# First hand-scheduled version of a pre-norm relational GNN layer: grouped five-engine pipeline, relation-1 fast path, and a general path behind a runtime flag

A Trainium2 kernel in raw Bass, reviewed for correctness before it was run.

## The reference

~~~python
import numpy as np
import jax
import jax.numpy as jnp
def _softmax(x, axis=-1):
    return jax.nn.softmax(x, axis=axis)
def _gelu(x):
    return jax.nn.gelu(x, approximate=True)
def _silu(x):
    return jax.nn.silu(x)
def _sigmoid(x):
    return jax.nn.sigmoid(x)
def _layernorm(x, axis=-1, eps=1e-05):
    m = jnp.mean(x, axis=axis, keepdims=True)
    v = jnp.var(x, axis=axis, keepdims=True)
    return (x - m) / jnp.sqrt(v + eps)
def _scatter_add(tgt, idx, src, axis=0):
    return tgt.at[idx].add(src)
def _segment_sum(src, seg, n):
    return jax.ops.segment_sum(src, seg, n)
kernel_name = 'mk_adj_preln_d1_adj_r2_c89a44'
def setup_inputs(seed: int=0):
    np.random.seed(seed)
    _w = jnp.asarray
    def _rec_inputs():
        import jax
        import jax.numpy as jnp
        _gk = jax.random.key(seed)
        x = -0.001547 + 1.001 * jax.random.normal(jax.random.fold_in(_gk, 1), (128, 128, 128), jnp.float32)
        _a = jax.random.bernoulli(jax.random.fold_in(_gk, 2), 0.125, (128, 128, 128))
        _a = jnp.logical_or(_a, jnp.eye(128, dtype=bool))
        adj = _a.astype(jnp.int32)
        _nm = jnp.ones((128, 128), dtype=bool)
        nodemask = jnp.where(_nm, 1.0, 0.0).astype(jnp.float32)
        return (x, adj, nodemask)
    x, adj, nodemask = _rec_inputs()
    def _L0_gnn_setup():
        import jax, jax.numpy as jnp
        import numpy as np
        D_MODEL = 128
        NUM_REL = 40
        def _direction(x, W, Wg, b, bg, adj, rel_ids):
            h = x @ W.T
            g = h @ Wg.T
            vals = (h[:, :, None, :] + b) * jax.nn.sigmoid(g[:, :, None, :] + bg)
            onehot = (adj[..., None] == rel_ids).astype(h.dtype)
            return jnp.einsum('bnmr,bmrd->bnd', onehot, vals)
        key = jax.random.key(seed)
        ks = jax.random.split(key, 16)
        B, N, d = (2, 256, D_MODEL)
        s = 0.02
        inp = {'node': jax.random.normal(ks[0], (B, N, d), dtype=jnp.float32), 'node_mask': jnp.ones((B, N), dtype=jnp.float32), 'adj_mat': jax.random.randint(ks[1], (B, N, N), 0, 41, dtype=jnp.int32), 'W_fwd': jax.random.normal(ks[2], (d, d), dtype=jnp.float32) * s, 'W_bwd': jax.random.normal(ks[3], (d, d), dtype=jnp.float32) * s, 'W_loop': jax.random.normal(ks[4], (d, d), dtype=jnp.float32) * s, 'Wg_fwd': jax.random.normal(ks[5], (d, d), dtype=jnp.float32) * s, 'Wg_bwd': jax.random.normal(ks[6], (d, d), dtype=jnp.float32) * s, 'Wg_loop': jax.random.normal(ks[7], (d, d), dtype=jnp.float32) * s, 'b_fwd': jax.random.normal(ks[8], (NUM_REL - 1, d), dtype=jnp.float32) * s, 'b_bwd': jax.random.normal(ks[9], (NUM_REL - 1, d), dtype=jnp.float32) * s, 'b_loop': jax.random.normal(ks[10], (1, d), dtype=jnp.float32) * s, 'bg_fwd': jax.random.normal(ks[11], (NUM_REL - 1, d), dtype=jnp.float32) * s, 'bg_bwd': jax.random.normal(ks[12], (NUM_REL - 1, d), dtype=jnp.float32) * s, 'bg_loop': jax.random.normal(ks[13], (1, d), dtype=jnp.float32) * s}
        return inp
    _L0_gnn_all = _L0_gnn_setup()
    _L0_gnn_in = {k: v for k, v in _L0_gnn_all.items() if k in ('W_fwd', 'W_bwd', 'W_loop', 'Wg_fwd', 'Wg_bwd', 'Wg_loop', 'b_fwd', 'b_bwd', 'b_loop', 'bg_fwd', 'bg_bwd', 'bg_loop')}
    del _L0_gnn_all
    return {'x': x, 'adj': adj, 'nodemask': nodemask, 'L0_gnn_W_fwd': _L0_gnn_in['W_fwd'], 'L0_gnn_W_bwd': _L0_gnn_in['W_bwd'], 'L0_gnn_W_loop': _L0_gnn_in['W_loop'], 'L0_gnn_Wg_fwd': _L0_gnn_in['Wg_fwd'], 'L0_gnn_Wg_bwd': _L0_gnn_in['Wg_bwd'], 'L0_gnn_Wg_loop': _L0_gnn_in['Wg_loop'], 'L0_gnn_b_fwd': _L0_gnn_in['b_fwd'], 'L0_gnn_b_bwd': _L0_gnn_in['b_bwd'], 'L0_gnn_b_loop': _L0_gnn_in['b_loop'], 'L0_gnn_bg_fwd': _L0_gnn_in['bg_fwd'], 'L0_gnn_bg_bwd': _L0_gnn_in['bg_bwd'], 'L0_gnn_bg_loop': _L0_gnn_in['bg_loop']}
def reference(x, adj, nodemask, L0_gnn_W_fwd, L0_gnn_W_bwd, L0_gnn_W_loop, L0_gnn_Wg_fwd, L0_gnn_Wg_bwd, L0_gnn_Wg_loop, L0_gnn_b_fwd, L0_gnn_b_bwd, L0_gnn_b_loop, L0_gnn_bg_fwd, L0_gnn_bg_bwd, L0_gnn_bg_loop):
    import jax
    import jax.numpy as jnp
    def _L0_gnn_ref(node, node_mask, adj_mat, W_fwd, W_bwd, W_loop, Wg_fwd, Wg_bwd, Wg_loop, b_fwd, b_bwd, b_loop, bg_fwd, bg_bwd, bg_loop):
        import jax, jax.numpy as jnp
        import numpy as np
        D_MODEL = 128
        NUM_REL = 40
        def _direction(x, W, Wg, b, bg, adj, rel_ids):
            h = x @ W.T
            g = h @ Wg.T
            vals = (h[:, :, None, :] + b) * jax.nn.sigmoid(g[:, :, None, :] + bg)
            onehot = (adj[..., None] == rel_ids).astype(h.dtype)
            return jnp.einsum('bnmr,bmrd->bnd', onehot, vals)
        rels = jnp.arange(2, NUM_REL + 1, dtype=adj_mat.dtype)
        rel1 = jnp.array([1], dtype=adj_mat.dtype)
        adj_t = jnp.swapaxes(adj_mat, -1, -2)
        out = _direction(node, W_fwd, Wg_fwd, b_fwd, bg_fwd, adj_mat, rels)
        out = out + _direction(node, W_bwd, Wg_bwd, b_bwd, bg_bwd, adj_t, rels)
        out = out + _direction(node, W_loop, Wg_loop, b_loop, bg_loop, adj_t, rel1)
        return jax.nn.relu(out)
    h = jnp.maximum(_layernorm(x, axis=-1), 0.0)
    x = x + _L0_gnn_ref(h, nodemask, adj, L0_gnn_W_fwd, L0_gnn_W_bwd, L0_gnn_W_loop, L0_gnn_Wg_fwd, L0_gnn_Wg_bwd, L0_gnn_Wg_loop, L0_gnn_b_fwd, L0_gnn_b_bwd, L0_gnn_b_loop, L0_gnn_bg_fwd, L0_gnn_bg_bwd, L0_gnn_bg_loop)
    return x
_drawn_inputs = setup_inputs
def setup_inputs(seed=0):
    import zlib
    import numpy as np
    out = dict(_drawn_inputs(seed))
    spreads = {}
    factors = {'L0_gnn_Wg_loop': 8.0, 'L0_gnn_bg_loop': 8.0}
    for name, (base, spread) in spreads.items():
        noise = np.random.default_rng([zlib.crc32(name.encode()), seed]).standard_normal(out[name].shape)
        drawn = base * np.exp(spread * noise) if base else spread * noise
        out[name] = jnp.asarray(drawn.astype(out[name].dtype))
    for name, factor in factors.items():
        out[name] = (out[name] * factor).astype(out[name].dtype)
    return out
~~~

## The kernel

A first version; none has passed the check yet.

The kernel keeps all 128 graphs in SBUF and pipelines them in groups of four. VectorE, Pool and ScalarE do layer norm, TensorE transposes and multiplies by the folded loop weights, ScalarE applies the sigmoid gate, and VectorE forms messages and masks and adds the residual. Loop biases enter PSUM through a matmul over three bf16 parts, so they keep fp32 accuracy. ScalarE also sums relu(adj - 1) for every chunk, and only a positive total sends all engines into the slower path for relations 2 to 40.

~~~python
from contextlib import ExitStack
import numpy as np
import concourse.bass as bass
from concourse import mybir
FP32, BF16, INT32 = mybir.dt.float32, mybir.dt.bfloat16, mybir.dt.int32
ALU = mybir.AluOpType
ACT = mybir.ActivationFunctionType
AX = mybir.AxisListType
EPS = 1e-5
GROUP = 4
CHUNK = 2
UNROLL = 4
REL_BLOCK = 3
def build(nc, x, adj, W_fwd, W_bwd, W_loop, Wg_fwd, Wg_bwd, Wg_loop,
          b_fwd, b_bwd, b_loop, bg_fwd, bg_bwd, bg_loop, out):
    B, N, D = x.shape
    NREL = b_fwd.shape[0]
    assert N == 128 and D == 128 and B % (GROUP * CHUNK) == 0 and NREL % REL_BLOCK == 0
    GROUPS = B // GROUP
    CHUNKS = GROUPS // CHUNK
    GC = GROUP * D
    CG = GROUP * CHUNK
    CC = CG * D
    STATS, NORM, HT, PROD = 6, 3, 2, 1
    LOOP_FROM = 2
    LOOP_TO = LOOP_FROM + (GROUPS - STATS - LOOP_FROM) // UNROLL * UNROLL
    assert LOOP_TO > LOOP_FROM
    LOAD_AHEAD = 6
    ctx = ExitStack()
    with ctx:
        def sb(name, shape, dt=FP32):
            return ctx.enter_context(nc.sbuf_tensor(name, shape, dt))
        def sem(name):
            return ctx.enter_context(nc.semaphore(name))
        SIDE = max(B * D, 2 * NREL * D + 36 * D)
        x_all = sb("x_all", [128, SIDE])
        adj_all = sb("adj_all", [128, SIDE], INT32)
        xn = sb("xn", [128, 2, GC])
        hT = sb("hT", [128, 2, GC])
        gate = sb("gate", [128, 2, GC])
        vals = sb("vals", [128, 2, GC])
        mask = sb("mask", [128, 2, GROUP * N])
        stats = sb("stats", [128, 2, CG, 6])
        moments = sb("moments", [128, 2, CG, 2])
        var_eps = sb("var_eps", [128, CG])
        rstd = sb("rstd", [128, 2, CG])
        mean_rstd = sb("mean_rstd", [128, CG])
        shift = sb("shift", [128, 2, CG])
        minus_half = sb("minus_half", [128, CG])
        minus_one = sb("minus_one", [128, 1])
        ident = sb("ident", [128, 128])
        ones = sb("ones", [128, 1])
        w_raw = sb("w_raw", [128, 2, 128])
        w_gT = sb("w_gT", [128, 128])
        w_loop = sb("w_loop", [128, 2, D])
        ones_b = sb("ones_b", [128, 128], BF16)
        bias_rows = sb("bias_rows", [128, 2, GC], BF16)
        bias_in = sb("bias_in", [3, 2, D])
        part = [sb(f"part{n}", [3, 2 * D], BF16) for n in range(3)]
        rest = [sb(f"rest{n}", [3, 2 * D]) for n in range(2)]
        mix = [sb(f"mix{n}", [3, 2 * D]) for n in range(2)]
        junk = sb("junk", [128, CC], BF16)
        high = sb("high", [128, CHUNKS])
        high_sum = sb("high_sum", [1, 1])
        flag = sb("flag", [1, 1], INT32)
        bank = [ctx.enter_context(nc.psum_tensor(f"bank{n}", [128, 512], FP32)) for n in range(8)]
        hT_ps, gate_ps, val_ps, agg_ps = bank[0:2], bank[2:4], bank[4:6], bank[6:8]
        x_loaded = [sem(f"x_loaded{n}") for n in range(2)]
        adj_loaded = [sem(f"adj_loaded{n}") for n in range(2)]
        w_loaded = sem("w_loaded")
        bias_loaded = sem("bias_loaded")
        const_ready = sem("const_ready")
        half_ready = sem("half_ready")
        w_turned = sem("w_turned")
        w_copied = sem("w_copied")
        bias_step = sem("bias_step")
        stat_step = sem("stat_step")
        stats_ready = sem("stats_ready")
        coef_step = sem("coef_step")
        coef_ready = sem("coef_ready")
        normed = sem("normed")
        turned = sem("turned")
        hT_ready = sem("hT_ready")
        gate_prod = sem("gate_prod")
        val_prod = sem("val_prod")
        gate_ready = sem("gate_ready")
        vals_ready = sem("vals_ready")
        mask_ready = sem("mask_ready")
        summed = sem("summed")
        out_ready = sem("out_ready")
        stored = sem("stored")
        high_ready = sem("high_ready")
        high_total = sem("high_total")
        flag_step = sem("flag_step")
        flag_ready = sem("flag_ready")
        adj_f32 = adj_all[:, :].bitcast(FP32)
        TABLE = NREL * D
        room = {"x": 0, "a": 0}
        def view(side, cols):
            base = x_all[:, :] if side == "x" else adj_f32
            at = room[side]
            room[side] += cols
            assert room[side] <= SIDE
            return base[:, at:at + cols]
        DIRS = (("fwd", W_fwd, Wg_fwd), ("bwd", W_bwd, Wg_bwd))
        b_tab = [view("x", TABLE) for _ in DIRS]
        bg_tab = [view("a", TABLE) for _ in DIRS]
        RB = REL_BLOCK * D
        g_x, g_xn, g_hT, g_adjf, g_adjT, g_out = (view("x", D) for _ in range(6))
        g_vals = [view("x", RB) for _ in range(2)] + [view("x", D)]
        g_P = view("x", 3 * D)
        b_loop_tab = view("x", D)
        g_W = view("x", 3 * D)
        g_gatein = [view("a", RB) for _ in range(2)] + [view("a", D)]
        g_gate = [view("a", RB) for _ in range(2)] + [view("a", D)]
        g_mask = [view("a", RB) for _ in range(2)] + [view("a", D)]
        g_G = view("a", 3 * D)
        bg_loop_tab = view("a", D)
        g_C = view("a", 3 * D)
        g_wraw = view("a", 4 * D)
        g_wgT = view("a", 2 * D)
        g_adj = sb("g_adj", [128, N], INT32)
        g_stats = sb("g_stats", [128, 6])
        g_moments = sb("g_moments", [128, 2])
        g_var = sb("g_var", [128, 1])
        g_rstd = sb("g_rstd", [128, 1])
        rel_int = sb("rel_int", [128, NREL], INT32)
        rel_id = sb("rel_id", [128, NREL])
        BLOCKS = NREL // REL_BLOCK
        UNITS = 2 * BLOCKS
        tab_loaded = sem("tab_loaded")
        rel_made = sem("rel_made")
        g_setup = sem("g_setup")
        g_w_turned = sem("g_w_turned")
        g_loaded = sem("g_loaded")
        g_stat_step = sem("g_stat_step")
        g_rstd_ready = sem("g_rstd_ready")
        g_normed = sem("g_normed")
        g_turned = sem("g_turned")
        g_hT_ready = sem("g_hT_ready")
        g_prod = sem("g_prod")
        g_PG = sem("g_PG")
        g_in_ready = sem("g_in_ready")
        g_gate_ready = sem("g_gate_ready")
        g_val_step = sem("g_val_step")
        g_vals_ready = sem("g_vals_ready")
        g_summed = sem("g_summed")
        l_in_ready = sem("l_in_ready")
        l_gate_ready = sem("l_gate_ready")
        l_val_step = sem("l_val_step")
        l_vals_ready = sem("l_vals_ready")
        g_out_ready = sem("g_out_ready")
        g_stored = sem("g_stored")
        def live(g):
            return not isinstance(g, int) or 0 <= g < GROUPS
        def late(g, slots=2):
            return not isinstance(g, int) or g >= slots
        def steps(eng, step, first, last):
            for t in range(first, LOOP_FROM):
                step(t, t // CHUNK, t % UNROLL)
            with eng.Fori(LOOP_FROM // CHUNK, (LOOP_TO - UNROLL) // CHUNK + 1, UNROLL // CHUNK) as c:
                for j in range(UNROLL):
                    step(c * CHUNK + j, c + j // CHUNK, (LOOP_FROM + j) % UNROLL)
            for t in range(LOOP_TO, last):
                step(t, t // CHUNK, t % UNROLL)
        def chunk_after(c, phase, ahead):
            return c + (phase % CHUNK + ahead) // CHUNK
        def arrived(eng, loaded, c, phase):
            p = phase // CHUNK % 2
            eng.wait_ge(loaded[p], (c - p) * 8 + 16)
        block = ctx.enter_context(nc.Block())
        @block.sync
        def _(sp):
            def load(c, p):
                if not isinstance(c, int) or c >= 2:
                    sp.wait_ge(x_loaded[p], (c - p) * 8)
                sp.dma_start(x_all_cols(c), x[bass.ds(c * CG, CG), :, :].rearrange("b n d -> n b d")
                             ).then_inc(x_loaded[p], 16)
                if not isinstance(c, int) or c >= 2:
                    sp.wait_ge(adj_loaded[p], (c - p) * 8)
                sp.dma_start(adj_all[:, bass.ds(c * CC, CC)].rearrange("p (b n) -> p b n", b=CG),
                             adj[bass.ds(c * CG, CG), :, :].rearrange("b n m -> n b m")
                             ).then_inc(adj_loaded[p], 16)
            def x_all_cols(c):
                return x_all[:, bass.ds(c * CC, CC)].rearrange("p (b d) -> p b d", b=CG)
            def store(c):
                sp.wait_ge(out_ready, c * CHUNK + CHUNK)
                sp.dma_start(out[bass.ds(c * CG, CG), :, :].rearrange("b n d -> n b d"),
                             x_all_cols(c)).then_inc(stored, 16)
            ahead = min(LOAD_AHEAD, CHUNKS)
            for c in range(ahead):
                load(c, c % 2)
            even = (CHUNKS - ahead) // 2 * 2
            if even:
                with sp.Fori(ahead, ahead + even - 1, 2) as c:
                    for j in range(2):
                        load(c + j, (ahead + j) % 2)
                        store(c + j - ahead)
            for c in range(even, CHUNKS):
                store(c)
            sp.wait_ge(stored, 16 * CHUNKS)
            sp.wait_ge(flag_ready, 1)
            with sp.If(sp.value_load(flag[0:1, 0:1], min_val=0, max_val=1) != 0):
                for d, (b_, bg_) in enumerate(((b_fwd, bg_fwd), (b_bwd, bg_bwd))):
                    sp.dma_start(b_tab[d], b_.rearrange("(o r) d -> o (r d)", o=1).to_broadcast([128, TABLE])
                                 ).then_inc(tab_loaded, 16)
                    sp.dma_start(bg_tab[d], bg_.rearrange("(o r) d -> o (r d)", o=1).to_broadcast([128, TABLE])
                                 ).then_inc(tab_loaded, 16)
                sp.dma_start(b_loop_tab, b_loop.to_broadcast([128, D])).then_inc(tab_loaded, 16)
                sp.dma_start(bg_loop_tab, bg_loop.to_broadcast([128, D])).then_inc(tab_loaded, 16)
                for d, (_, W, Wg) in enumerate(DIRS):
                    sp.dma_start(g_wraw[:, 2 * d * D:2 * d * D + D], W).then_inc(tab_loaded, 16)
                    sp.dma_start(g_wraw[:, 2 * d * D + D:2 * d * D + 2 * D], Wg).then_inc(tab_loaded, 16)
                with sp.Fori(0, B) as b:
                    sp.dma_start(g_x, x[bass.ds(b, 1), :, :].rearrange("o n d -> n (o d)")
                                 ).then_inc(g_loaded, 16)
                    sp.dma_start(g_adj[:, :], adj[bass.ds(b, 1), :, :].rearrange("o n m -> n (o m)")
                                 ).then_inc(g_loaded, 16)
                    sp.wait_ge(g_out_ready, b + 2)
                    sp.dma_start(out[bass.ds(b, 1), :, :].rearrange("o n d -> n (o d)"), g_out
                                 ).then_inc(g_stored, 16)
                    sp.wait_ge(g_stored, b * 16 + 16)
        @block.gpsimd
        def _(pool):
            pool.memset(minus_half[:, :], -0.5).then_inc(half_ready, 1)
            pool.memset(ident[:, :], 0.0).then_inc(const_ready, 1)
            pool.wait_ge(const_ready, 1)
            pool.affine_select(out=ident[:, :], in_=ident[:, :], compare_op=ALU.not_equal, fill=1.0,
                               base=0, pattern=[[-1, 128]], channel_multiplier=1).then_inc(const_ready, 1)
            pool.memset(ones_b[:, :], 1.0).then_inc(const_ready, 1)
            pool.memset(ones[:, :], 1.0).then_inc(const_ready, 1)
            pool.wait_ge(half_ready, 1)
            def coefficients(c, p):
                pool.wait_ge(stats_ready, c + 1)
                if not isinstance(c, int) or c >= 2:
                    pool.wait_ge(normed, c * CHUNK - CHUNK)
                pool.tensor_scalar(var_eps[:, :], moments[:, p, :, 1], 1.0, EPS, ALU.mult, ALU.add
                                   ).then_inc(coef_step, 1)
                pool.wait_ge(coef_step, c * 3 + 1)
                pool.tensor_tensor(rstd[:, p, :], var_eps[:, :], minus_half[:, :], ALU.pow
                                   ).then_inc(coef_step, 1)
                pool.wait_ge(coef_step, c * 3 + 2)
                pool.tensor_tensor(mean_rstd[:, :], moments[:, p, :, 0], rstd[:, p, :], ALU.mult
                                   ).then_inc(coef_step, 1)
                pool.wait_ge(coef_step, c * 3 + 3)
                pool.tensor_scalar(shift[:, p, :], mean_rstd[:, :], -1.0, 0.0, ALU.mult, ALU.add
                                   ).then_inc(coef_ready, 1)
            with_loop = CHUNKS // 2 * 2
            for c in range(2):
                coefficients(c, c)
            with pool.Fori(2, with_loop - 1, 2) as c:
                for j in range(2):
                    coefficients(c + j, j)
            for c in range(with_loop, CHUNKS):
                coefficients(c, c % 2)
            pool.wait_ge(flag_ready, 1)
            with pool.If(pool.value_load(flag[0:1, 0:1], min_val=0, max_val=1) != 0):
                pool.iota(rel_int[:, :], pattern=[[1, NREL]], base=2, channel_multiplier=0
                          ).then_inc(rel_made, 1)
                with pool.Fori(0, B) as b:
                    pool.wait_ge(g_stat_step, b * 3 + 3)
                    pool.tensor_tensor(g_rstd[:, :], g_var[:, :], minus_half[:, 0:1], ALU.pow
                                       ).then_inc(g_rstd_ready, 1)
        @block.scalar
        def _(act):
            act.dma_start(w_raw[:, 0, :], W_loop).then_inc(w_loaded, 16)
            act.dma_start(w_raw[:, 1, :], Wg_loop).then_inc(w_loaded, 16)
            act.dma_start(bias_in[:, 0, :], b_loop.to_broadcast([3, D])).then_inc(bias_loaded, 16)
            act.dma_start(bias_in[:, 1, :], bg_loop.to_broadcast([3, D])).then_inc(bias_loaded, 16)
            def normalise(g, c, phase):
                s, p = phase % 2, phase // CHUNK % 2
                if phase % CHUNK == 0:
                    act.wait_ge(coef_ready, c + 1)
                if late(g):
                    act.wait_ge(turned, g - 1)
                for j in range(GROUP):
                    k = phase % CHUNK * GROUP + j
                    last = nc.scalar.activation(
                        xn[:, s, j * D:j * D + D], x_all[:, bass.ds(g * GC + j * D, D)], ACT.Identity,
                        bias=shift[:, p, k:k + 1], scale=rstd[:, p, k:k + 1])
                last.then_inc(normed, 1)
            def relu_turned(g, phase):
                s = phase % 2
                act.wait_ge(turned, g + 1)
                if late(g):
                    act.wait_ge(val_prod, g - 1)
                nc.scalar.activation(hT[:, s, :], hT_ps[s][:, :], ACT.Relu).then_inc(hT_ready, 1)
            def sigmoid(g, phase):
                s = phase % 2
                act.wait_ge(gate_prod, g + 1)
                if late(g):
                    act.wait_ge(vals_ready, g - 1)
                nc.scalar.activation(gate[:, s, :], gate_ps[s][:, :], ACT.Sigmoid).then_inc(gate_ready, 1)
            def watch(c, phase):
                arrived(act, adj_loaded, c, phase)
                nc.scalar.activation(junk[:, :], adj_all[:, bass.ds(c * CC, CC)], ACT.Relu,
                                     bias=minus_one[:, :],
                                     accum_out=high[:, bass.ds(c, 1)]).then_inc(high_ready, 1)
            def step(t, c, phase):
                if live(t):
                    sigmoid(t, phase)
                if live(t + HT):
                    relu_turned(t + HT, (phase + HT) % UNROLL)
                if live(t + NORM):
                    normalise(t + NORM, chunk_after(c, phase, NORM), (phase + NORM) % UNROLL)
                if phase % 2 == 1 and live(t + 1):
                    watch(chunk_after(c, phase, 1), (phase + 1) % UNROLL)
            act.wait_ge(const_ready, 5)
            steps(act, step, -NORM, GROUPS)
            act.wait_ge(flag_ready, 1)
            with act.If(act.value_load(flag[0:1, 0:1], min_val=0, max_val=1) != 0):
                with act.Fori(0, B) as b:
                    act.wait_ge(g_turned, b + 1)
                    nc.scalar.activation(g_hT, bank[0][:, 0:D], ACT.Relu)
                    nc.scalar.activation(g_adjT, bank[1][:, 0:N], ACT.Copy).then_inc(g_hT_ready, 1)
                    act.wait_ge(g_prod, b + 1)
                    nc.scalar.activation(g_P, bank[2][:, 0:3 * D], ACT.Copy)
                    nc.scalar.activation(g_G, bank[3][:, 0:3 * D], ACT.Copy).then_inc(g_PG, 1)
                    act.wait_ge(l_in_ready, b + 1)
                    nc.scalar.activation(g_gate[2], g_gatein[2], ACT.Sigmoid).then_inc(l_gate_ready, 1)
                    with act.Fori(0, BLOCKS) as k:
                        for d in range(2):
                            act.wait_ge(g_in_ready, b * UNITS + k * 2 + (d + 1))
                            nc.scalar.activation(g_gate[d], g_gatein[d], ACT.Sigmoid
                                                 ).then_inc(g_gate_ready, 1)
        @block.vector
        def _(dve):
            nc.vector.memset(minus_one[:, :], -1.0).then_inc(const_ready, 1)
            nc.vector.memset(bias_rows[:, :, :], 0.0).then_inc(bias_step, 1)
            def row_stats(g, c, phase):
                p = phase // CHUNK % 2
                if phase % CHUNK == 0:
                    arrived(dve, x_loaded, c, phase)
                for j in range(GROUP):
                    k = phase % CHUNK * GROUP + j
                    last = nc.vector.bn_stats(stats[:, p, k, :], x_all[:, bass.ds(g * GC + j * D, D)])
                if phase % CHUNK == CHUNK - 1:
                    last.then_inc(stat_step, 1)
                    dve.wait_ge(stat_step, c + 1)
                    if late(g, 2 * CHUNK):
                        dve.wait_ge(coef_ready, c - 1)
                    for k in range(CG):
                        last = nc.vector.bn_aggr(moments[:, p, k, :], stats[:, p, k, :])
                    last.then_inc(stats_ready, 1)
            def messages(g, phase):
                s = phase % 2
                dve.wait_ge(val_prod, g + 1)
                dve.wait_ge(gate_ready, g + 1)
                if late(g):
                    dve.wait_ge(summed, g - 1)
                nc.vector.tensor_tensor(vals[:, s, :], val_ps[s][:, :], gate[:, s, :], ALU.mult
                                        ).then_inc(vals_ready, 1)
            def edges(g, c, phase):
                s = phase % 2
                if phase % CHUNK == 0:
                    arrived(dve, adj_loaded, c, phase)
                if late(g):
                    dve.wait_ge(summed, g - 1)
                nc.vector.tensor_scalar(mask[:, s, :], adj_all[:, bass.ds(g * GC, GC)], 1.0, None,
                                        ALU.is_equal).then_inc(mask_ready, 1)
            def output(g, phase):
                s = phase % 2
                dve.wait_ge(summed, g + 1)
                cols = x_all[:, bass.ds(g * GC, GC)]
                nc.vector.scalar_tensor_tensor(out=cols, in0=agg_ps[s][:, :], scalar=0.0, in1=cols,
                                               op0=ALU.max, op1=ALU.add).then_inc(out_ready, 1)
            def step(t, c, phase):
                if live(t):
                    messages(t, phase)
                if live(t - 1):
                    output(t - 1, (phase - 1) % UNROLL)
                if live(t + 1):
                    edges(t + 1, chunk_after(c, phase, 1), (phase + 1) % UNROLL)
                if live(t + STATS):
                    row_stats(t + STATS, chunk_after(c, phase, STATS), (phase + STATS) % UNROLL)
            dve.wait_ge(w_turned, 1)
            nc.vector.tensor_copy(w_loop[:, 0, :], bank[6][:, 0:128])
            nc.vector.tensor_copy(w_gT[:, :], bank[6][:, 128:256]).then_inc(w_copied, 1)
            dve.wait_ge(w_turned, 2)
            nc.vector.tensor_copy(w_loop[:, 1, :], bank[7][:, 0:128]).then_inc(w_copied, 1)
            dve.wait_ge(bias_loaded, 32)
            b_row = bias_in[:, :, :].rearrange("p a d -> p (a d)")
            nc.vector.tensor_copy(part[0][:, :], b_row).then_inc(bias_step, 1)
            dve.wait_ge(bias_step, 2)
            nc.vector.tensor_tensor(rest[0][:, :], b_row, part[0][:, :], ALU.subtract).then_inc(bias_step, 1)
            dve.wait_ge(bias_step, 3)
            nc.vector.tensor_copy(part[1][:, :], rest[0][:, :]).then_inc(bias_step, 1)
            dve.wait_ge(bias_step, 4)
            nc.vector.tensor_tensor(rest[1][:, :], rest[0][:, :], part[1][:, :], ALU.subtract
                                    ).then_inc(bias_step, 1)
            dve.wait_ge(bias_step, 5)
            nc.vector.tensor_copy(part[2][:, :], rest[1][:, :]).then_inc(bias_step, 1)
            dve.wait_ge(const_ready, 5)
            nc.vector.tensor_scalar(mix[0][:, :], part[0][:, :], ident[0:3, 0:1], None, ALU.mult
                                    ).then_inc(bias_step, 1)
            dve.wait_ge(bias_step, 7)
            nc.vector.scalar_tensor_tensor(out=mix[1][:, :], in0=part[1][:, :], scalar=ident[0:3, 1:2],
                                           in1=mix[0][:, :], op0=ALU.mult, op1=ALU.add).then_inc(bias_step, 1)
            dve.wait_ge(bias_step, 8)
            nc.vector.scalar_tensor_tensor(out=mix[0][:, :], in0=part[2][:, :], scalar=ident[0:3, 2:3],
                                           in1=mix[1][:, :], op0=ALU.mult, op1=ALU.add).then_inc(bias_step, 1)
            dve.wait_ge(bias_step, 9)
            for a in range(2):
                for j in range(GROUP):
                    nc.vector.tensor_copy(bias_rows[0:3, a, j * D:j * D + D], mix[0][:, a * D:a * D + D]
                                          ).then_inc(bias_step, 1)
            steps(dve, step, -STATS, GROUPS + 1)
            dve.wait_ge(high_total, 1)
            nc.vector.reduce_sum(high_sum[:, :], bank[0][0:1, 0:CHUNKS], axis=AX.X).then_inc(flag_step, 1)
            dve.wait_ge(flag_step, 1)
            nc.vector.tensor_scalar(flag[:, :], high_sum[:, :], 0.5, None, ALU.is_gt).then_inc(flag_ready, 1)
            dve.wait_ge(flag_ready, 1)
            with dve.If(dve.value_load(flag[0:1, 0:1], min_val=0, max_val=1) != 0):
                dve.wait_ge(rel_made, 1)
                nc.vector.tensor_copy(rel_id[:, :], rel_int[:, :]).then_inc(g_summed, 1)
                nc.vector.tensor_copy(g_W[:, 2 * D:3 * D], w_loop[:, 0, :]).then_inc(g_summed, 1)
                nc.vector.tensor_copy(g_C[:, 2 * D:3 * D], w_loop[:, 1, :]).then_inc(g_out_ready, 1)
                for d in range(2):
                    dve.wait_ge(g_w_turned, 2 * d + 1)
                    nc.vector.tensor_copy(g_W[:, d * D:d * D + D], bank[6][:, 0:128])
                    nc.vector.tensor_copy(g_wgT[:, d * D:d * D + D], bank[6][:, 128:256]
                                          ).then_inc(g_setup, 1)
                    dve.wait_ge(g_w_turned, 2 * d + 2)
                    nc.vector.tensor_copy(g_C[:, d * D:d * D + D], bank[7][:, 0:128]).then_inc(g_setup, 1)
                dve.wait_ge(tab_loaded, 16 * 10)
                def wide(ap, n):
                    return ap.unsqueeze(1).to_broadcast([128, n, D])
                def blocks(ap, n):
                    return ap.rearrange("p (r d) -> p r d", r=n)
                with dve.Fori(0, B) as b:
                    dve.wait_ge(g_loaded, b * 32 + 32)
                    nc.vector.tensor_copy(g_adjf, g_adj[:, :])
                    nc.vector.bn_stats(g_stats[:, :], g_x).then_inc(g_stat_step, 1)
                    dve.wait_ge(g_stat_step, b * 3 + 1)
                    nc.vector.bn_aggr(g_moments[:, :], g_stats[:, :]).then_inc(g_stat_step, 1)
                    dve.wait_ge(g_stat_step, b * 3 + 2)
                    nc.vector.tensor_scalar(g_var[:, :], g_moments[:, 1:2], EPS, None, ALU.add
                                            ).then_inc(g_stat_step, 1)
                    dve.wait_ge(g_rstd_ready, b + 1)
                    nc.vector.tensor_scalar(g_xn, g_x, g_moments[:, 0:1], g_rstd[:, 0:1],
                                            ALU.subtract, ALU.mult).then_inc(g_normed, 1)
                    dve.wait_ge(g_PG, b + 1)
                    nc.vector.tensor_tensor(g_gatein[2], g_G[:, 2 * D:3 * D], bg_loop_tab, ALU.add
                                            ).then_inc(l_in_ready, 1)
                    nc.vector.tensor_scalar(g_mask[2], g_adjf, 1.0, None, ALU.is_equal)
                    nc.vector.tensor_tensor(g_vals[2], g_P[:, 2 * D:3 * D], b_loop_tab, ALU.add
                                            ).then_inc(l_val_step, 1)
                    dve.wait_ge(l_val_step, b + 1)
                    dve.wait_ge(l_gate_ready, b + 1)
                    nc.vector.tensor_tensor(g_vals[2], g_vals[2], g_gate[2], ALU.mult
                                            ).then_inc(l_vals_ready, 1)
                    with dve.Fori(0, BLOCKS) as k:
                        for d in range(2):
                            nc.vector.tensor_tensor(
                                blocks(g_gatein[d], REL_BLOCK), wide(g_G[:, d * D:d * D + D], REL_BLOCK),
                                blocks(bg_tab[d][:, bass.ds(k * RB, RB)], REL_BLOCK), ALU.add
                            ).then_inc(g_in_ready, 1)
                        for d in range(2):
                            dve.wait_ge(g_summed, b * UNITS + k * 2 + (d + 1))
                            nc.vector.tensor_tensor(
                                blocks(g_mask[d], REL_BLOCK), wide((g_adjT, g_adjf)[d], REL_BLOCK),
                                rel_id[:, bass.ds(k * REL_BLOCK, REL_BLOCK)].unsqueeze(2)
                                .to_broadcast([128, REL_BLOCK, N]), ALU.is_equal)
                            nc.vector.tensor_tensor(
                                blocks(g_vals[d], REL_BLOCK), wide(g_P[:, d * D:d * D + D], REL_BLOCK),
                                blocks(b_tab[d][:, bass.ds(k * RB, RB)], REL_BLOCK), ALU.add
                            ).then_inc(g_val_step, 1)
                            dve.wait_ge(g_val_step, b * UNITS + k * 2 + (d + 1))
                            dve.wait_ge(g_gate_ready, b * UNITS + k * 2 + (d + 1))
                            nc.vector.tensor_tensor(g_vals[d], g_vals[d], g_gate[d], ALU.mult
                                                    ).then_inc(g_vals_ready, 1)
                    dve.wait_ge(g_summed, b * UNITS + (UNITS + 2))
                    nc.vector.scalar_tensor_tensor(out=g_out, in0=bank[4][:, 0:D], scalar=0.0, in1=g_x,
                                                   op0=ALU.max, op1=ALU.add).then_inc(g_out_ready, 1)
        @block.tensor
        def _(pe):
            def turn_weights(raw_w, raw_g, gT, ready, copied, at):
                nc.tensor.transpose(bank[6][:, 0:128], raw_w, ident[:, :])
                nc.tensor.transpose(bank[6][:, 128:256], raw_g, ident[:, :]).then_inc(ready, 1)
                pe.wait_ge(copied, at)
                nc.tensor.matmul(bank[7][:, 0:128], raw_w, gT, start=True, stop=True).then_inc(ready, 1)
            pe.wait_ge(const_ready, 5)
            pe.wait_ge(w_loaded, 32)
            turn_weights(w_raw[:, 0, :], w_raw[:, 1, :], w_gT[:, :], w_turned, w_copied, 1)
            def turn_rows(g, phase):
                s = phase % 2
                pe.wait_ge(normed, g + 1)
                if late(g):
                    pe.wait_ge(hT_ready, g - 1)
                for j in range(GROUP):
                    last = nc.tensor.transpose(hT_ps[s][:, j * N:j * N + N], xn[:, s, j * D:j * D + D],
                                               ident[:, :])
                last.then_inc(turned, 1)
            def products(g, phase):
                s = phase % 2
                pe.wait_ge(hT_ready, g + 1)
                for a, ps, free, ready in ((1, gate_ps[s], gate_ready, gate_prod),
                                           (0, val_ps[s], vals_ready, val_prod)):
                    if late(g):
                        pe.wait_ge(free, g - 1)
                    nc.tensor.matmul(ps[:, :], ones_b[:, :], bias_rows[:, a, :], start=True, stop=False)
                    for j in range(GROUP):
                        last = nc.tensor.matmul(ps[:, j * D:j * D + D], hT[:, s, j * N:j * N + N],
                                                w_loop[:, a, :], start=False, stop=(j == GROUP - 1),
                                                skip_group_check=True)
                    last.then_inc(ready, 1)
            def aggregate(g, phase):
                s = phase % 2
                pe.wait_ge(mask_ready, g + 1)
                pe.wait_ge(vals_ready, g + 1)
                if late(g):
                    pe.wait_ge(out_ready, g - 1)
                for j in range(GROUP):
                    last = nc.tensor.matmul(agg_ps[s][:, j * D:j * D + D], mask[:, s, j * N:j * N + N],
                                            vals[:, s, j * D:j * D + D], start=True, stop=True)
                last.then_inc(summed, 1)
            def step(t, c, phase):
                if live(t + HT):
                    turn_rows(t + HT, (phase + HT) % UNROLL)
                if live(t + PROD):
                    if isinstance(t, int) and t == -PROD:
                        pe.wait_ge(w_copied, 2)
                        pe.wait_ge(bias_step, 9 + 2 * GROUP)
                    products(t + PROD, (phase + PROD) % UNROLL)
                if live(t):
                    aggregate(t, phase)
            steps(pe, step, -HT, GROUPS)
            pe.wait_ge(high_ready, CHUNKS)
            pe.wait_ge(hT_ready, GROUPS)
            nc.tensor.matmul(bank[0][0:1, 0:CHUNKS], ones[:, :], high[:, :], start=True, stop=True
                             ).then_inc(high_total, 1)
            pe.wait_ge(flag_ready, 1)
            with pe.If(pe.value_load(flag[0:1, 0:1], min_val=0, max_val=1) != 0):
                pe.wait_ge(tab_loaded, 16 * 10)
                for d in range(2):
                    if d:
                        pe.wait_ge(g_setup, 2)
                    turn_weights(g_wraw[:, 2 * d * D:2 * d * D + D],
                                 g_wraw[:, 2 * d * D + D:2 * d * D + 2 * D],
                                 g_wgT[:, d * D:d * D + D], g_w_turned, g_setup, 2 * d + 1)
                pe.wait_ge(g_setup, 4)
                with pe.Fori(0, B) as b:
                    pe.wait_ge(g_normed, b + 1)
                    nc.tensor.transpose(bank[0][:, 0:N], g_xn, ident[:, :])
                    nc.tensor.transpose(bank[1][:, 0:N], g_adjf, ident[:, :]).then_inc(g_turned, 1)
                    pe.wait_ge(g_hT_ready, b + 1)
                    nc.tensor.matmul(bank[2][:, 0:3 * D], g_hT, g_W, start=True, stop=True)
                    nc.tensor.matmul(bank[3][:, 0:3 * D], g_hT, g_C, start=True, stop=True
                                     ).then_inc(g_prod, 1)
                    pe.wait_ge(l_vals_ready, b + 1)
                    pe.wait_ge(g_out_ready, b + 1)
                    nc.tensor.matmul(bank[4][:, 0:D], g_mask[2], g_vals[2], start=True, stop=False,
                                     skip_group_check=True)
                    with pe.Fori(0, BLOCKS) as k:
                        for d in range(2):
                            pe.wait_ge(g_vals_ready, b * UNITS + k * 2 + (d + 1))
                            for r in range(REL_BLOCK):
                                last = nc.tensor.matmul(bank[4][:, 0:D], g_mask[d][:, r * N:r * N + N],
                                                        g_vals[d][:, r * D:r * D + D], start=False,
                                                        stop=False, skip_group_check=True)
                            last.then_inc(g_summed, 1)
_INS = ["x", "adj", "L0_gnn_W_fwd", "L0_gnn_W_bwd", "L0_gnn_W_loop", "L0_gnn_Wg_fwd", "L0_gnn_Wg_bwd",
        "L0_gnn_Wg_loop", "L0_gnn_b_fwd", "L0_gnn_b_bwd", "L0_gnn_b_loop", "L0_gnn_bg_fwd",
        "L0_gnn_bg_bwd", "L0_gnn_bg_loop"]
def kernel(**inputs):
    import concourse.bacc as bacc
    from concourse.bass_utils import run_bass_kernel_spmd
    nc = bacc.Bacc("TRN2", target_bir_lowering=False, num_devices=1)
    arrays, args = {}, []
    for name in _INS:
        a = np.ascontiguousarray(inputs[name])
        arrays[f"in_{name}"] = a
        args.append(nc.dram_tensor(f"in_{name}", a.shape, mybir.dt.from_np(a.dtype), kind="ExternalInput").ap())
    out = nc.dram_tensor("out", arrays["in_x"].shape, FP32, kind="ExternalOutput").ap()
    build(nc, *args, out)
    r = run_bass_kernel_spmd(nc, [arrays], core_ids=[0])
    return r.results[0]["out"]
~~~

## The check

The check is the build for the chip, then a run in the instruction-level simulator with its race detector on. The run must end, and the outputs must be finite and agree with the reference within bounds. The ways it can end:

A. it passes
B. a data race: two accesses to the same memory (SBUF, PSUM or DRAM) that nothing orders, a PSUM bank conflict among them
C. a semaphore race: a wait that different increments can meet, or an increment or clear that is not ordered with a wait and can change what the wait sees
D. deadlock or hang: instructions wait on each other for ever, whether the build finds the cycle, the simulator stops, or the run times out
E. NaN or inf turns up in an output or on the way
F. wrong values: finite, but they differ from the reference by more than the check allows
G. a read of memory that was never written or still holds another tile's data, or an access out of bounds
H. the build refuses the kernel: no space, an operand or instruction that the hardware rules do not allow, or a check of the builder such as low-precision accumulation
I. the chip stops the program with an error

## The review, before the run

With these inputs `adj` holds only 0 and 1, so `flag` is 0. The fallback must build but does not run.

**Algebra: safe.** `mask` is `adj[m, n] == 1` with m on partitions. Used as lhsT it sums over m, which matches `adj_t`. `w_loop[:, 0]` is W.T, and `matmul(bank[7], raw_w, gT)` gives W.T·Wg.T. `bn_aggr` yields the biased variance that the reference uses.

**Loop bounds: safe.** GROUPS=32, CHUNKS=16, LOOP_TO=26. The main loop runs c=1,3,…,11, which covers t=2..25, and the largest lookahead group is 31. `watch` runs at t=-1,1,…,29, so `high_ready` reaches 16.

**Input DMAs: safe.** `load` waits `x_loaded[p] >= (c - p) * 8` before issuing, so one DMA is in flight per semaphore. `arrived` waits for (c-p)*8+16, which is exact. `w_loaded` and `bias_loaded` are waited at their totals of 32. `stored` is waited only at 256.

**Two-slot buffers: safe.**
- `xn` is freed by `turned >= g-1`, and `hT` by `val_prod >= g-1`.
- `gate` is freed by `vals_ready >= g-1`; `vals` and `mask` by `summed >= g-1`.
- `rstd` and `shift` are freed by `normed >= 2c-2`, and `moments` by `coef_ready >= c-1`.

**PSUM: safe on ordering.** Banks 0-1 wait on `hT_ready`, 2-3 on `gate_ready`, 4-5 on `vals_ready`, 6-7 on `out_ready`. The weight setup in banks 6-7 ends with `w_copied >= 2` before any aggregate. The final flag matmul into bank 0 waits `hT_ready >= 32`.

The bias group opens a whole bank with `stop=False` and only its last slice stops. The slices carry `skip_group_check=True` but the opener does not. The written-bit arithmetic is right; a simulator group check is a risk.

**Deadlock: none found.** In step t, ACT's `sigmoid(t)` needs PE's step t-1, DVE's `messages(t)` needs that sigmoid, and PE's `aggregate(t)` needs those messages. Each `store` in the SP loop trails its load by seven chunks or fewer, and DVE needs the loaded chunk later than that.

**Bias steps: safe.** Memset 1, parts and rests 2-6, mixes 7-9, eight copies to 17. PE waits for 9+2*GROUP=17. Only DVE increments `bias_step`.

**Constants: the doubtful place.** `const_ready` receives five increments from two engines:
- Pool: `memset(ident)`, `affine_select`, `memset(ones_b)`, `memset(ones)`.
- DVE: `nc.vector.memset(minus_one[:, :], -1.0).then_inc(const_ready, 1)`.

Waits for 5 need all of them and are unambiguous. Pool, however, runs `pool.wait_ge(const_ready, 1)` between `memset(ident)` and the `affine_select` that reads and rewrites `ident`. That wait is meant for Pool's own memset.

The DVE memset is DVE's first instruction and covers one column. Nothing orders it after Pool's work, and Pool first fills `minus_half` and then 128 columns of `ident`. DVE can therefore supply the first count. The wait then passes with value 1 and proves nothing about `ident`.

The author gave `minus_half` its own `half_ready`, which would have kept count 1 exact had DVE not shared `const_ready`. On silicon each Q7 core reads back only its own partitions here, so values may survive. A race detector should still object, either to the wait itself or to the unordered `ident` accesses. `minus_one` needs its own semaphore, or Pool should wait on a semaphore that only the `ident` memset increments.

**Memory: safe.** About 162 KiB of SBUF per partition, eight PSUM banks, fewer than 70 semaphores. Every byte read in the fast path is written first.

**Build risk.** Many register-valued waits per loop, Pool `pow`, and `If`/`value_load` on five engines.

Least trusted: `pool.wait_ge(const_ready, 1)`.

A 0.09, B 0.14, C 0.60, D 0.02, E 0.01, F 0.02, G 0.02, H 0.08, I 0.02

Forecast: C.

## The result

The version failed with a semaphore race.

~~~text
SemaphoreRace: Pool (I-222) waits for semaphore $106 const_ready >= 1, which can be met by Pool (I-218) (incremented it to 1) and also by DVE (I-677) (incremented it to 2): on hardware the wait may pass after either.
~~~

## The repair

A later version passed the same check. Against the failing version:

~~~diff
--- before.py
+++ after.py
@@ -41,10 +41,14 @@
         vals = sb("vals", [128, 2, GC])
         mask = sb("mask", [128, 2, GROUP * N])
         stats = sb("stats", [128, 2, CG, 6])
-        moments = sb("moments", [128, 2, CG, 2])
-        var_eps = sb("var_eps", [128, CG])
+        sum_neg = sb("sum_neg", [128, CG])
+        diff = sb("diff", [128, CG])
+        diff_sq = sb("diff_sq", [128, CG])
+        squares = sb("squares", [128, CG])
+        var4 = sb("var4", [128, CG])
+        mean_neg = sb("mean_neg", [128, 2, CG])
+        var_eps = sb("var_eps", [128, 2, CG])
         rstd = sb("rstd", [128, 2, CG])
-        mean_rstd = sb("mean_rstd", [128, CG])
         shift = sb("shift", [128, 2, CG])
         minus_half = sb("minus_half", [128, CG])
         minus_one = sb("minus_one", [128, 1])
@@ -71,12 +75,14 @@
         bias_loaded = sem("bias_loaded")
         const_ready = sem("const_ready")
         half_ready = sem("half_ready")
+        minus_ready = sem("minus_ready")
         w_turned = sem("w_turned")
         w_copied = sem("w_copied")
         bias_step = sem("bias_step")
         stat_step = sem("stat_step")
+        var_step = sem("var_step")
         stats_ready = sem("stats_ready")
-        coef_step = sem("coef_step")
+        rstd_ready = sem("rstd_ready")
         coef_ready = sem("coef_ready")
         normed = sem("normed")
         turned = sem("turned")
@@ -171,22 +177,26 @@
         block = ctx.enter_context(nc.Block())
         @block.sync
         def _(sp):
+            def places(c):
+                if isinstance(c, int):
+                    return c * CG, c * CC
+                return sp.snap(c * CG), sp.snap(c * CC)
             def load(c, p):
+                at, col = places(c)
                 if not isinstance(c, int) or c >= 2:
                     sp.wait_ge(x_loaded[p], (c - p) * 8)
-                sp.dma_start(x_all_cols(c), x[bass.ds(c * CG, CG), :, :].rearrange("b n d -> n b d")
-                             ).then_inc(x_loaded[p], 16)
-                if not isinstance(c, int) or c >= 2:
                     sp.wait_ge(adj_loaded[p], (c - p) * 8)
-                sp.dma_start(adj_all[:, bass.ds(c * CC, CC)].rearrange("p (b n) -> p b n", b=CG),
-                             adj[bass.ds(c * CG, CG), :, :].rearrange("b n m -> n b m")
+                sp.dma_start(x_all[:, bass.ds(col, CC)].rearrange("p (b d) -> p b d", b=CG),
+                             x[bass.ds(at, CG), :, :].rearrange("b n d -> n b d")).then_inc(x_loaded[p], 16)
+                sp.dma_start(adj_all[:, bass.ds(col, CC)].rearrange("p (b n) -> p b n", b=CG),
+                             adj[bass.ds(at, CG), :, :].rearrange("b n m -> n b m")
                              ).then_inc(adj_loaded[p], 16)
-            def x_all_cols(c):
-                return x_all[:, bass.ds(c * CC, CC)].rearrange("p (b d) -> p b d", b=CG)
             def store(c):
+                at, col = places(c)
                 sp.wait_ge(out_ready, c * CHUNK + CHUNK)
-                sp.dma_start(out[bass.ds(c * CG, CG), :, :].rearrange("b n d -> n b d"),
-                             x_all_cols(c)).then_inc(stored, 16)
+                sp.dma_start(out[bass.ds(at, CG), :, :].rearrange("b n d -> n b d"),
+                             x_all[:, bass.ds(col, CC)].rearrange("p (b d) -> p b d", b=CG)
+                             ).then_inc(stored, 16)
             ahead = min(LOAD_AHEAD, CHUNKS)
             for c in range(ahead):
                 load(c, c % 2)
@@ -211,7 +221,9 @@
                 for d, (_, W, Wg) in enumerate(DIRS):
                     sp.dma_start(g_wraw[:, 2 * d * D:2 * d * D + D], W).then_inc(tab_loaded, 16)
                     sp.dma_start(g_wraw[:, 2 * d * D + D:2 * d * D + 2 * D], Wg).then_inc(tab_loaded, 16)
+                sp.sem_inc(g_stored, 16)
                 with sp.Fori(0, B) as b:
+                    sp.wait_ge(g_stored, b * 16 + 16)
                     sp.dma_start(g_x, x[bass.ds(b, 1), :, :].rearrange("o n d -> n (o d)")
                                  ).then_inc(g_loaded, 16)
                     sp.dma_start(g_adj[:, :], adj[bass.ds(b, 1), :, :].rearrange("o n m -> n (o m)")
@@ -219,7 +231,7 @@
                     sp.wait_ge(g_out_ready, b + 2)
                     sp.dma_start(out[bass.ds(b, 1), :, :].rearrange("o n d -> n (o d)"), g_out
                                  ).then_inc(g_stored, 16)
-                    sp.wait_ge(g_stored, b * 16 + 16)
+                sp.wait_ge(g_stored, 16 * B + 16)
         @block.gpsimd
         def _(pool):
             pool.memset(minus_half[:, :], -0.5).then_inc(half_ready, 1)
@@ -234,16 +246,10 @@
                 pool.wait_ge(stats_ready, c + 1)
                 if not isinstance(c, int) or c >= 2:
                     pool.wait_ge(normed, c * CHUNK - CHUNK)
-                pool.tensor_scalar(var_eps[:, :], moments[:, p, :, 1], 1.0, EPS, ALU.mult, ALU.add
-                                   ).then_inc(coef_step, 1)
-                pool.wait_ge(coef_step, c * 3 + 1)
-                pool.tensor_tensor(rstd[:, p, :], var_eps[:, :], minus_half[:, :], ALU.pow
-                                   ).then_inc(coef_step, 1)
-                pool.wait_ge(coef_step, c * 3 + 2)
-                pool.tensor_tensor(mean_rstd[:, :], moments[:, p, :, 0], rstd[:, p, :], ALU.mult
-                                   ).then_inc(coef_step, 1)
-                pool.wait_ge(coef_step, c * 3 + 3)
-                pool.tensor_scalar(shift[:, p, :], mean_rstd[:, :], -1.0, 0.0, ALU.mult, ALU.add
+                pool.tensor_tensor(rstd[:, p, :], var_eps[:, p, :], minus_half[:, :], ALU.pow
+                                   ).then_inc(rstd_ready, 1)
+                pool.wait_ge(rstd_ready, c + 1)
+                pool.tensor_tensor(shift[:, p, :], mean_neg[:, p, :], rstd[:, p, :], ALU.mult
                                    ).then_inc(coef_ready, 1)
             with_loop = CHUNKS // 2 * 2
             for c in range(2):
@@ -305,7 +311,7 @@
                     normalise(t + NORM, chunk_after(c, phase, NORM), (phase + NORM) % UNROLL)
                 if phase % 2 == 1 and live(t + 1):
                     watch(chunk_after(c, phase, 1), (phase + 1) % UNROLL)
-            act.wait_ge(const_ready, 5)
+            act.wait_ge(minus_ready, 1)
             steps(act, step, -NORM, GROUPS)
             act.wait_ge(flag_ready, 1)
             with act.If(act.value_load(flag[0:1, 0:1], min_val=0, max_val=1) != 0):
@@ -325,7 +331,7 @@
                                                  ).then_inc(g_gate_ready, 1)
         @block.vector
         def _(dve):
-            nc.vector.memset(minus_one[:, :], -1.0).then_inc(const_ready, 1)
+            nc.vector.memset(minus_one[:, :], -1.0).then_inc(minus_ready, 1)
             nc.vector.memset(bias_rows[:, :, :], 0.0).then_inc(bias_step, 1)
             def row_stats(g, c, phase):
                 p = phase // CHUNK % 2
@@ -336,12 +342,26 @@
                     last = nc.vector.bn_stats(stats[:, p, k, :], x_all[:, bass.ds(g * GC + j * D, D)])
                 if phase % CHUNK == CHUNK - 1:
                     last.then_inc(stat_step, 1)
-                    dve.wait_ge(stat_step, c + 1)
+                    st = stats[:, p, :, :]
+                    dve.wait_ge(stat_step, c * 3 + 1)
+                    nc.vector.scalar_tensor_tensor(out=sum_neg[:, :], in0=st[:, :, 1], scalar=-1.0,
+                                                   in1=st[:, :, 4], op0=ALU.mult, op1=ALU.subtract)
+                    nc.vector.tensor_tensor(squares[:, :], st[:, :, 2], st[:, :, 5], ALU.add)
+                    nc.vector.tensor_tensor(diff[:, :], st[:, :, 1], st[:, :, 4], ALU.subtract
+                                            ).then_inc(stat_step, 1)
+                    dve.wait_ge(stat_step, c * 3 + 2)
+                    nc.vector.tensor_tensor(diff_sq[:, :], diff[:, :], diff[:, :], ALU.mult
+                                            ).then_inc(stat_step, 1)
                     if late(g, 2 * CHUNK):
                         dve.wait_ge(coef_ready, c - 1)
-                    for k in range(CG):
-                        last = nc.vector.bn_aggr(moments[:, p, k, :], stats[:, p, k, :])
-                    last.then_inc(stats_ready, 1)
+                    nc.vector.tensor_scalar(mean_neg[:, p, :], sum_neg[:, :], 0.5, None, ALU.mult)
+                    dve.wait_ge(stat_step, c * 3 + 3)
+                    nc.vector.scalar_tensor_tensor(out=var4[:, :], in0=squares[:, :], scalar=4.0 / D,
+                                                   in1=diff_sq[:, :], op0=ALU.mult, op1=ALU.add
+                                                   ).then_inc(var_step, 1)
+                    dve.wait_ge(var_step, c + 1)
+                    nc.vector.tensor_scalar(var_eps[:, p, :], var4[:, :], 0.25, EPS, ALU.mult, ALU.add
+                                            ).then_inc(stats_ready, 1)
             def messages(g, phase):
                 s = phase % 2
                 dve.wait_ge(val_prod, g + 1)
@@ -390,7 +410,7 @@
                                     ).then_inc(bias_step, 1)
             dve.wait_ge(bias_step, 5)
             nc.vector.tensor_copy(part[2][:, :], rest[1][:, :]).then_inc(bias_step, 1)
-            dve.wait_ge(const_ready, 5)
+            dve.wait_ge(const_ready, 4)
             nc.vector.tensor_scalar(mix[0][:, :], part[0][:, :], ident[0:3, 0:1], None, ALU.mult
                                     ).then_inc(bias_step, 1)
             dve.wait_ge(bias_step, 7)
@@ -411,6 +431,7 @@
             nc.vector.tensor_scalar(flag[:, :], high_sum[:, :], 0.5, None, ALU.is_gt).then_inc(flag_ready, 1)
             dve.wait_ge(flag_ready, 1)
             with dve.If(dve.value_load(flag[0:1, 0:1], min_val=0, max_val=1) != 0):
+                dve.wait_ge(stored, 16 * CHUNKS)
                 dve.wait_ge(rel_made, 1)
                 nc.vector.tensor_copy(rel_id[:, :], rel_int[:, :]).then_inc(g_summed, 1)
                 nc.vector.tensor_copy(g_W[:, 2 * D:3 * D], w_loop[:, 0, :]).then_inc(g_summed, 1)
@@ -429,9 +450,9 @@
                     return ap.rearrange("p (r d) -> p r d", r=n)
                 with dve.Fori(0, B) as b:
                     dve.wait_ge(g_loaded, b * 32 + 32)
-                    nc.vector.tensor_copy(g_adjf, g_adj[:, :])
                     nc.vector.bn_stats(g_stats[:, :], g_x).then_inc(g_stat_step, 1)
                     dve.wait_ge(g_stat_step, b * 3 + 1)
+                    nc.vector.tensor_copy(g_adjf, g_adj[:, :])
                     nc.vector.bn_aggr(g_moments[:, :], g_stats[:, :]).then_inc(g_stat_step, 1)
                     dve.wait_ge(g_stat_step, b * 3 + 2)
                     nc.vector.tensor_scalar(g_var[:, :], g_moments[:, 1:2], EPS, None, ALU.add
@@ -479,7 +500,7 @@
                 nc.tensor.transpose(bank[6][:, 128:256], raw_g, ident[:, :]).then_inc(ready, 1)
                 pe.wait_ge(copied, at)
                 nc.tensor.matmul(bank[7][:, 0:128], raw_w, gT, start=True, stop=True).then_inc(ready, 1)
-            pe.wait_ge(const_ready, 5)
+            pe.wait_ge(const_ready, 4)
             pe.wait_ge(w_loaded, 32)
             turn_weights(w_raw[:, 0, :], w_raw[:, 1, :], w_gT[:, :], w_turned, w_copied, 1)
             def turn_rows(g, phase):
@@ -501,8 +522,7 @@
                     nc.tensor.matmul(ps[:, :], ones_b[:, :], bias_rows[:, a, :], start=True, stop=False)
                     for j in range(GROUP):
                         last = nc.tensor.matmul(ps[:, j * D:j * D + D], hT[:, s, j * N:j * N + N],
-                                                w_loop[:, a, :], start=False, stop=(j == GROUP - 1),
-                                                skip_group_check=True)
+                                                w_loop[:, a, :], start=False, stop=(j == GROUP - 1))
                     last.then_inc(ready, 1)
             def aggregate(g, phase):
                 s = phase % 2
~~~

## Which parts matter

Each of these was run through the same check:

- only the part of the repair at lines 393 to 414 (from `dve.wait_ge(const_ready, 5)`) of the failing version: failed with a semaphore race, as before
- only the part of the repair at lines 432 to 505 (from `nc.vector.tensor_copy(g_adjf, g_adj[:, :])`) of the failing version: failed with a semaphore race, as before
- the repair without its part at lines 393 to 414 (from `dve.wait_ge(const_ready, 5)`) of the failing version: deadlocked ("DeadlockException: Deadlock detected! / simulate(): machine quiescent with 47 timeline(s) still parked — deadlock: /   core 0 I-1233: parked on DeviceAcquire { device: Engine { engine: PE, component: WAIT_STAGE }, role: OTHER, parts: DeviceParts { mask: 65535, mode: 0 } }")
- the repair without its part at lines 432 to 505 (from `nc.vector.tensor_copy(g_adjf, g_adj[:, :])`) of the failing version: deadlocked ("DeadlockException: Deadlock detected! / simulate(): machine quiescent with 31 timeline(s) still parked — deadlock: /   core 0 I-1228: parked on SemWait { wait: SyncWait { sync_type: semaphore, id: 106, ant_name: Some("const_ready"), wait_mode: sem_ge_imm, wait_value: Some(5), wait_reg: None }, receive_overhead_ns: 12 }")

## Why

**The fault.** `const_ready` counts five increments from two engines. Pool makes four: `memset(ident)`, the `affine_select`, `memset(ones_b)` and `memset(ones)`. DVE makes one: `nc.vector.memset(minus_one[:, :], -1.0).then_inc(const_ready, 1)`.

Pool also waits on this semaphore in the middle of its own sequence. `pool.wait_ge(const_ready, 1)` stands between the memset of `ident` and the `affine_select` that reads and rewrites `ident`. The wait is meant for that memset.

**How the message arises.** The memset of `ident` is Pool's only increment of `const_ready` before the wait, so I-218 is that memset. DVE increments `const_ready` only at the `minus_one` memset, so I-677 is that one. It is the first instruction in DVE's block and waits for nothing.

In the simulated run Pool's increment came first, to 1, and DVE's second, to 2. That order happened to be the wanted one. Nothing in the code enforces it. If DVE comes first, the count is 1 before `ident` is known to be filled, and the wait passes.

The three waits for 5 were not ambiguous, because only all five increments add up to 5.

**What removes it.** The DVE memset now increments a new semaphore, `minus_ready`. `const_ready` is left to Pool alone. Pool's second increment sits behind the wait in Pool's program, so only the memset of `ident` can bring the count to 1. This cures the fault, since the wait now proves what it was meant to prove.

The remaining lines of this cure follow from that move and from the count falling from 5 to 4:
- ACT, whose main path needs only `minus_one`, waits for `minus_ready` at 1.
- DVE and PE wait for `const_ready` at 4.

**What the partial runs show.** Each of the two tested parts alone failed with a semaphore race, as before; the wait it named is not printed. They hold the new DVE and PE thresholds but not the move to `minus_ready`.

Leaving either part out of the repair deadlocked:
- Without lines 432 to 505, `pe.wait_ge(const_ready, 5)` remains. It is the first instruction PE issues, ahead of the call of `turn_weights`. After Pool's fourth increment no further one exists. The message shows a timeline parked on `const_ready` with `wait_value: Some(5)`, and this is the only such wait left.
- Without lines 393 to 414, `dve.wait_ge(const_ready, 5)` remains. It stands in DVE's bias setup, before `steps(dve, ...)`, which holds every `row_stats`. Pool's `coefficients` waits for `stats_ready`, ACT's `normalise` for `coef_ready`, and PE's first `turn_rows` for `normed`. The printed line names only PE's wait stage. The chain comes from the code and fits it.

Those deadlocks are made by half of the repair. They are not a second fault in the first version.

**What has no part in this message.** The following do not touch `const_ready`:
- replacing `bn_aggr` by written-out mean and variance, with `rstd_ready` and `var_step`;
- the `snap` calls and the regrouped load waits;
- the `g_stored`, `stored` and `g_adjf` changes in the fallback;
- the dropped `skip_group_check=True`.

The last of these, the `stored` wait and the `g_adjf` move lie inside the tested parts, so those runs do not separate them from the threshold changes.

**Not settled.** The check stopped at its first fault. Whether moving the one increment and correcting the three waits would have passed alone is not run. The other edits may answer later faults or have other reasons.

## On a chip

The tool message says that on hardware the wait may pass after either increment, so on a chip Pool's guard on `ident` could prove nothing; a stale read there could spoil the identity behind every transpose. Whether wrong values would really follow is not shown: the Trainium skill's GPSIMD Engine Reference reports stale reads where one Q7 core reads what a different core wrote in the preceding Pool instruction, and `affine_select` here works in place on `ident`, so if it keeps each core to its own partitions that case does not arise.

## The review in hindsight

The review chose C and named the exact wait. The deciding step was to list the five increments of `const_ready` by engine and set them against each wait. It separated the waits for 5, which "need all of them and are unambiguous", from Pool's wait for 1, which DVE can satisfy because its memset is "DVE's first instruction". That is the tool's objection, named before the run.

It left open whether the detector would object "either to the wait itself or to the unordered `ident` accesses". The message settles that: it reports the wait.

Its advice, "`minus_one` needs its own semaphore", is what the repair does. The advice stops short of a consequence the runs make visible. Once the DVE increment leaves `const_ready`, the total is 4, and each wait for 5 must change with it. Leaving either the DVE or the PE wait at 5 deadlocked.

## What to carry to other kernels

For each semaphore, list every increment with its engine. Where several engines share it, check for each wait below the full total that the code's order fixes which increments make up that value; here the waits for the total of all five increments could be met only by all of them. A simulated run that happened to take the wanted order proves nothing about the wait. When an increment moves to another semaphore, recount every remaining wait on the old one: a threshold left above the new total is a deadlock.
